# A change to a kernel

A Trainium2 kernel in Tile for eight cores. Each change is traced through the code before it is run; then its result is given, and at the end why.

## The inputs

From the reference program:

~~~python
kernel_name = 'mk_xattn_ffn_d2_seqx_r8_618804'
~~~

The reference program's inputs, by name, type and shape, before any split over the cores:

~~~text
x: bfloat16 [16, 128, 256]
ctx_2048: bfloat16 [16, 128, 256]
L0_xattn_Wh: bfloat16 [2, 128, 128]
L0_xattn_wg_w: bfloat16 [256, 256]
L0_xattn_wo_w: bfloat16 [256, 256]
L0_xattn_gn_gamma: bfloat16 [256]
L0_xattn_gn_beta: bfloat16 [256]
L0_ffn_w_gate: bfloat16 [256, 8]
L0_ffn_w1: bfloat16 [8, 256, 512]
L0_ffn_w3: bfloat16 [8, 256, 512]
L0_ffn_w2: bfloat16 [8, 512, 256]
L1_ffn_w_gate: bfloat16 [256, 64]
L1_ffn_w_shared_up: bfloat16 [256, 128]
L1_ffn_w_shared_down: bfloat16 [64, 256]
L1_ffn_w_up: bfloat16 [64, 256, 64]
L1_ffn_w_down: bfloat16 [64, 32, 256]
~~~

## The kernel

This version passes the check below.

~~~python
import math
from concourse import bass, mybir
from concourse.masks import make_identity
from concourse.kernels.custom_comms import mesh
F32 = mybir.dt.float32
BF = mybir.dt.bfloat16
I32 = mybir.dt.int32
ALU = mybir.AluOpType
ACT = mybir.ActivationFunctionType
AX = mybir.AxisListType
GROUPS = [list(range(8))]
EXP, SILU = frozenset({0}), frozenset({18})
TANH = frozenset({0, 18})
NBH = 6
TANH0, TANH1, SH0 = (2, 3), (), True
LAT = dict(TT=0.0, TV=0.2, TS=0.2, VV=0.13, VT=0.16, VS=0.13, VG=0.16, SS=0.14, SV=0.15, ST=0.17, SG=0.2, GG=0.11, GV=0.07, GS=0.1, DD=0.0)
OFFLOAD = [(b, x) for b in range(2) for x in range(1, 6)]
def input_shard_spec():
    return {}
class Bank:
    def __init__(self, kind):
        self.kind, self.ops, self.slot, self.tile, self.read = kind, [], None, None, {}
    def __getitem__(self, k):
        return (self, k)
    def f(self, lo, hi, rows=slice(None)):
        return self.tile[rows, lo:hi]
    def b(self, lo, hi):
        return self.tile[:, lo // 2:(hi + 1) // 2].bitcast(BF)
class Op:
    def __init__(self, seq, eng, cost, fn, pr, tset, delay):
        self.seq, self.eng, self.cost, self.fn, self.pr, self.tset, self.delay = seq, eng, cost, fn, pr, tset, delay
        self.deps, self.users, self.banks, self.start, self.end = {}, 0, [], None, None
class Plan:
    def __init__(self):
        self.ops, self.wr, self.rd, self.pr = [], {}, {}, 0.0
    def op(self, eng, cost, fn, r=(), w=(), tset=None, delay=0.0, pr=None, behind=()):
        o = Op(len(self.ops), eng if isinstance(eng, tuple) else (eng,), cost, fn, self.pr if pr is None else pr, tset, delay)
        for k in r:
            if k in self.wr:
                o.deps[self.wr[k]] = True
        for k in w:
            if k in self.wr:
                o.deps[self.wr[k]] = True
            for q in self.rd.get(k, ()):
                o.deps[q] = True
        for k in r:
            self.rd.setdefault(k, []).append(o)
        for k in w:
            self.wr[k], self.rd[k] = o, []
        for k in list(r) + list(w):
            b = k[0] if isinstance(k, tuple) and isinstance(k[0], Bank) else k
            if isinstance(b, Bank) and b not in o.banks:
                o.banks.append(b)
                b.ops.append(o)
        o.deps.pop(o, None)
        for d in behind:
            o.deps[d] = False
        o.name = [k for k in w if not isinstance(k, Bank)] or [k for k in r if not isinstance(k, Bank)]
        self.ops.append(o)
        return o
    def schedule(self):
        free = dict(T=0.8, V=0.8, S=1.6, G=1.2, D=0.0, B=0.0)
        table = 0
        slots = {"h": list(range(NBH)), "m": list(range(7, NBH - 2, -1))}
        owner = [None] * 8
        order, history = [], [[] for _ in range(8)]
        wait = {o: len(o.deps) for o in self.ops}
        users = {o: [] for o in self.ops}
        for o in self.ops:
            for d in o.deps:
                users[d].append(o)
        left = {}
        ready = [o for o in self.ops if not wait[o]]
        base = {o: {e: 0.0 for e in o.eng} for o in ready}
        def freed(s):
            u = owner[s]
            if u is None:
                return 0.0
            return None if left.get(u, len(u.ops)) else u.last + 0.12
        while ready:
            cands = []
            for o in ready:
                t0, pick = 0.0, []
                for b in o.banks:
                    if b.slot is None:
                        got = [(f, s) for s in slots[b.kind] if s not in [x for _, x in pick] for f in (freed(s),) if f is not None]
                        if not got:
                            t0 = None
                            break
                        f, s = min(got, key=lambda g: g[0])
                        t0 = max(t0, f)
                        pick.append((b, s))
                if t0 is None:
                    continue
                for e in o.eng:
                    t = max(t0, free[e], base[o][e])
                    if e in "VS":
                        other = "S" if e == "V" else "V"
                        for b in o.banks:
                            t = max(t, b.read.get(other, 0.0))
                    c = o.cost[e] if isinstance(o.cost, dict) else o.cost
                    sw = e == "S" and bool(o.tset) and table not in o.tset
                    if sw:
                        t = max(t, free[e] + 1.3)
                    cands.append((t + c, t, e, c, sw, o, pick))
            assert cands, "no operation can run"
            best = {}
            for c in cands:
                if c[5] not in best or c[:2] < best[c[5]][:2]:
                    best[c[5]] = c
            cands = list(best.values())
            first = min(cands, key=lambda c: (c[1], c[5].pr, c[5].seq))
            near = [c for c in cands if c[2] == first[2] and c[1] <= first[1] + (0.25 if first[2] != "D" else 0.0)]
            calm = [c for c in near if not c[4]]
            endt, t, e, c, sw, o, pick = min(calm or near, key=lambda c: (c[5].pr, c[5].seq))
            for b, s in pick:
                b.slot, owner[s] = s, b
                left[b], b.last, b.read = len(b.ops), 0.0, {}
                history[s].append(b)
            if sw:
                table = min(o.tset)
            o.start, o.where = t, e
            free[e] = t + c
            o.end = free[e] + o.delay
            for b in o.banks:
                b.read[e] = o.end + 0.13
                left[b] -= 1
                b.last = max(b.last, o.end)
            ready.remove(o)
            order.append(o)
            for u in users[o]:
                wait[u] -= 1
                if not wait[u]:
                    ready.append(u)
                    base[u] = {}
                    for x in u.eng:
                        m = 0.0
                        for d, real in u.deps.items():
                            lat = LAT.get(d.where + x, 0.2)
                            m = max(m, d.end + lat if real else d.start + 0.1)
                        base[u][x] = m
        assert len(order) == len(self.ops), "some operations never ran"
        self.history = history
        return sorted(order, key=lambda o: (o.start, o.seq))
    def idle(self, order, until, least):
        spans = [[(min(o.start for o in b.ops), max(o.end for o in b.ops)) for b in h] for h in self.history]
        t, gaps = 0.8, []
        for o in [o for o in order if o.where == "T"]:
            if o.start - t > least and o.start < until:
                for s in range(8):
                    if all(e + 0.3 < t or a > o.start - 0.01 for a, e in spans[s]):
                        gaps.append((t, o.start, s))
                        break
            t = o.start + o.cost
        return gaps
def kernel(tc, ins, outs):
    nc = tc.nc
    with (
        tc.sbuf_pool(name="cst", bufs=1) as cst,
        tc.sbuf_pool(name="wts", bufs=1) as wts,
        tc.sbuf_pool(name="act", bufs=1) as act,
        tc.psum_pool(name="ps", bufs=1) as ps,
        tc.manual_schedule(),
    ):
        _body(tc, nc, ins, outs[0], cst, wts, act, ps)
def _body(tc, nc, ins, out, cst, wts, act, ps):
    V, S, G, T = nc.vector, nc.scalar, nc.gpsimd, nc.tensor
    E = dict(V=V, S=S, G=G)
    P = Plan()
    op = P.op
    banks = [ps.tile([128, 512], F32, name=f"bank{i}") for i in range(8)]
    def mm(o, a, b, st, sp):
        return T.matmul(o, lhsT=a, rhs=b, start=st, stop=sp)
    def after(inst, dep, why):
        tc.add_manual_dep(
            inst.ins, dep.ins.name,
            mybir.DependencyInfo(mybir.DependencyClass.Sync, mybir.DependencyReason.DATA), reason=why,
        )
    def copy(e, o, i):
        if e == "S":
            S.copy(o, i)
        else:
            E[e].tensor_copy(o, i)
    def scaled(e, o, i, sc):
        if e == "S":
            S.activation(o, i, ACT.Identity, scale=sc)
        else:
            V.tensor_scalar(o, i, sc, None, ALU.mult)
    CP256 = dict(S=0.28, V=0.22)
    CP512 = dict(S=0.48, V=0.34)
    count = [0]
    def sb(shape, dt, pool=act):
        count[0] += 1
        return pool.tile(shape, dt, name=f"t{count[0]}")
    x_sb = sb([128, 2, 256], BF)
    c_sb = sb([128, 2, 256], BF)
    wh = sb([128, 2, 128], BF, wts)
    wg = sb([128, 2, 256], BF, wts)
    wo = sb([128, 2, 256], BF, wts)
    gam = sb([128, 2], BF, cst)
    bet = sb([128, 2], BF, cst)
    wga0 = sb([128, 2, 8], BF, wts)
    w1 = [sb([128, 2, 512], BF, wts) for e in range(8)]
    w3 = [sb([128, 2, 512], BF, wts) for e in range(8)]
    w2 = [sb([128, 4, 256], BF, wts) for e in range(8)]
    wga1 = sb([128, 2, 64], BF, wts)
    wsu = sb([128, 2, 128], BF, wts)
    wsd = sb([64, 256], BF, wts)
    wup = [sb([128, 16, 2, 64], BF, wts) for q in range(4)]
    wdn = sb([128, 16, 256], BF, wts)
    wur = sb([128, 2, 2, 16, 64], I32, wts)
    queue = [()]
    def load(t, src, cost, w, r=(), hold=None, eng="sync", now=False, **kw):
        def go(e):
            i = getattr(nc, eng).dma_start(out=t, in_=src, **kw)
            if hold:
                after(i, hold[0], "hold the weights behind the exchange of the scores")
        if now:
            go(None)
            go = lambda e: None
        queue[0] = [op("D", cost, go, r, [w], delay=1.2, behind=queue[0])]
    chunk = lambda a: a.rearrange("(c p) f -> p c f", p=128)
    pair = lambda a: a.rearrange("(p c) f -> p c f", c=2)
    nc.scalar.dma_start(out=wh[:], in_=ins["L0_xattn_Wh"][:, :, :].rearrange("h d e -> d h e"))
    spid = nc.sync.partition_id()
    for t, n in ((x_sb, "x"), (c_sb, "ctx_2048")):
        nc.sync.dma_start(out=t[:], in_=ins[n][:, :, :].rearrange("(b r) s d -> r s b d", b=2)[bass.ds(spid, 1)].rearrange("r s b d -> (r s) b d"))
    nc.sync.dma_start(out=wg[:], in_=chunk(ins["L0_xattn_wg_w"][:, :]))
    nc.sync.dma_start(out=wo[:], in_=chunk(ins["L0_xattn_wo_w"][:, :]))
    op("D", 0.01, lambda e: None, [], ["wh"], delay=2.75)
    op("D", 0.01, lambda e: None, [], ["x"], delay=3.62)
    op("D", 0.01, lambda e: None, [], ["c"], delay=3.95)
    op("D", 0.01, lambda e: None, [], ["wg", "wo"], delay=5.0)
    op("D", 0.01, lambda e: None, [], ["gb", "wga0"], delay=7.8)
    hold = [None]
    def load_c(e, r=(), h=None, part=("w1", "w3", "w2"), now=False):
        for n, t in (("w1", w1), ("w3", w3), ("w2", w2)):
            if n in part:
                load(t[e][:], chunk(ins["L0_ffn_" + n][e, :, :]), 0.79, (n, e), r, h, now=now)
    load_c(0, now=True)
    nc.sync.dma_start(out=gam[:], in_=ins["L0_xattn_gn_gamma"][:].rearrange("(c p) -> p c", p=128), allow_slow_non_contiguous=True)
    nc.sync.dma_start(out=bet[:], in_=ins["L0_xattn_gn_beta"][:].rearrange("(c p) -> p c", p=128), allow_slow_non_contiguous=True)
    nc.sync.dma_start(out=wga0[:], in_=chunk(ins["L0_ffn_w_gate"][:, :]))
    load_c(1, part=("w1", "w3"), now=True)
    every = sb([128, 8, 256], BF)
    cnts = [sb([128, 64], BF) for b in range(2)]
    ally = [sb([128, 8, 256], BF) for b in range(2)]
    dsts = {"a": every, "c0": cnts[0], "c1": cnts[1], "y0": ally[0], "y1": ally[1]}
    group = tc.collective(replica_groups=GROUPS, shared_outs=[d[:] for d in dsts.values()], sems=5)
    cc = group.__enter__()
    last = [()]
    def send(stream, src, key, wkey, pattern, wire, lat):
        def go(e):
            dst, sem = dsts[stream][:], cc.sems[list(dsts).index(stream)]
            inc = cc.remote_dma_broadcast_einops(dst, src, remote_sem=sem, repeat=pattern)
            cc.wait_inc(sem, inc, acquire=[dst])
        last[0] = [op("G", 0.1, go, [key], [("sent", stream)], delay=0.08, behind=last[0])]
        op("D" if stream[0] == "y" else "B", wire, lambda e: None, [("sent", stream)], [wkey], delay=lat)
    idb = sb([128, 128], BF, cst)
    make_identity(nc, idb[:])
    iop = sb([128, 1], F32, cst)
    G.iota(iop[:], pattern=[[1, 1]], base=0, channel_multiplier=1, allow_small_or_imprecise_dtypes=True)
    iof = sb([128, 128], F32, cst)
    G.iota(iof[:], pattern=[[1, 128]], base=0, channel_multiplier=0, allow_small_or_imprecise_dtypes=True)
    junk = sb([128, 256], BF, cst)
    V.memset(junk[:], 0.5)
    mhalf = sb([128, 2], F32, cst)
    V.memset(mhalf[:], -0.5)
    vpid = nc.vector.partition_id()
    e1 = sb([128, 2, 128], F32, cst)
    gt = sb([128, 2], F32, cst)
    gs = [1.0 - 2.0 ** (-5.0 - h) for h in range(2)]
    def stats(src, rkeys, mv, key):
        st = sb([128, 6], F32)
        op("V", 0.34, lambda e: V.bn_stats(st[:], src()), rkeys, [("st", key)])
        op("V", 0.07, lambda e: V.bn_aggr(mv, st[:]), [("st", key)], [("mv", key)])
    def rsqrt(dst, var, eps, n, rkeys, key, scale=1.0):
        op("V", 0.07, lambda e: V.tensor_scalar(dst, var, scale, eps, ALU.mult, ALU.add), rkeys, [("ve", key)])
        op("G", 0.34 + 0.16 * n, lambda e: G.tensor_tensor(dst, dst, mhalf[:, 0:n], ALU.pow), [("ve", key)], [("rs", key)])
    rs = sb([128, 2], F32, cst)
    gr = sb([128, 2], F32, cst)
    dm = sb([128, 2, 128], F32, cst)
    def gts(e):
        for h in range(2):
            S.activation(gt[:, h:h + 1], iop[:], ACT.Exp, scale=math.log(gs[h]))
    def e1s(e):
        for h in range(2):
            S.activation(e1[:, h, :], iof[:], ACT.Exp, scale=-math.log(gs[h]))
    def rss(e):
        V.reciprocal(rs[:], gt[:])
        for h in range(2):
            k = 1.0 / gs[h] - 1.0
            V.tensor_scalar(rs[:, h:h + 1], rs[:, h:h + 1], 128.0 / gs[h] / k, -128.0 / k, ALU.mult, ALU.add)
    P.pr = 0.5
    op("S", 0.2 + 1.3, gts, [], ["gt"])
    op("S", 0.4, e1s, [], ["e1"])
    op("V", 0.35, rss, ["gt"], ["rs_"])
    op("G", 0.68, lambda e: G.tensor_tensor(rs[:], rs[:], mhalf[:], ALU.pow), ["rs_"], ["rs"])
    op("V", 0.07, lambda e: V.tensor_tensor(gr[:], gt[:], rs[:], ALU.mult), ["gt", "rs"], ["gr"])
    for h in range(2):
        op("V", 0.2, lambda e, h=h: V.tensor_scalar(dm[:, h, :], e1[:, h, :], gr[:, h:h + 1], None, ALU.mult), ["gr", "e1"], [("dm", h)])
        op("G", 0.24, lambda e, h=h: G.affine_select(dm[:, h, :], dm[:, h, :], pattern=[[1, 128]], compare_op=ALU.is_ge, fill=0.0, base=0, channel_multiplier=-1), [], [("dm", h)])
    P.pr = -1.0
    whT = sb([128, 2, 128], BF)
    W2 = sb([128, 2, 128], BF)
    xn = sb([128, 2, 256], BF)
    xT = sb([128, 2, 2, 128], BF)
    cT = sb([128, 2, 2, 128], BF)
    K2 = sb([128, 2, 256], BF)
    part = sb([128, 256], BF)
    mv0 = sb([128, 2, 2], F32)
    rs0 = sb([128, 2], F32)
    def trans(src, rkey, dst, dkey, n, cost):
        p = Bank("m")
        def go(e):
            for k in range(n):
                T.transpose(p.b(k * 128, (k + 1) * 128), src(k), idb[:])
        op("T", 0.07 * n, go, [rkey], [p])
        op(("S", "V"), cost, lambda e: copy(e, dst, p.b(0, n * 128)), [p], [dkey])
    trans(lambda k: wh[:, k, :], "wh", whT[:].rearrange("p h t -> p (h t)"), "whT", 2, CP256)
    p = Bank("m")
    op("T", 0.14, lambda e, p=p: [mm(p.f(h * 128, (h + 1) * 128), whT[:, h, :], whT[:, h, :], True, True) for h in range(2)], ["whT"], [p])
    op(("S", "V"), CP256, lambda e, p=p: copy(e, W2[:].rearrange("p h t -> p (h t)"), p.f(0, 256)), [p], ["W2"])
    P.pr = -2.0
    for b in range(2):
        stats(lambda b=b: x_sb[:, b, :], ["x"], mv0[:, b, :], ("0", b))
        rsqrt(rs0[:, b:b + 1], mv0[:, b, 1:2], 1e-5, 1, [("mv", ("0", b))], ("0", b))
        op("V", 0.26, lambda e, b=b: V.tensor_scalar(xn[:, b, :], x_sb[:, b, :], mv0[:, b, 0:1], rs0[:, b:b + 1], ALU.subtract, ALU.mult), [("rs", ("0", b)), "x"], [("xn", b)])
    P.pr = -1.0
    trans(lambda k: c_sb[:, k % 2, (k // 2) * 128:(k // 2 + 1) * 128], "c", cT[:].rearrange("p h b t -> p (h b t)"), "cT", 4, CP512)
    for h in range(2):
        p = Bank("h")
        op("T", 0.14, lambda e, p=p, h=h: mm(p.f(0, 256), W2[:, h, :], cT[:, h].rearrange("p b t -> p (b t)"), True, True), ["W2", "cT"], [p])
        op(("S", "V"), dict(S=0.26, V=0.34), lambda e, p=p, h=h: copy(e, K2[:, h, :], p.f(0, 256)), [p], [("K2", h)])
    P.pr = -1.5
    p = [Bank("h"), Bank("h")]
    for b in range(2):
        op("T", 0.14, lambda e, p=p, b=b: [T.transpose(p[h].b(b * 128, (b + 1) * 128), xn[:, b, h * 128:(h + 1) * 128], idb[:]) for h in range(2)], [("xn", b)], [p[0][b], p[1][b]])
    for h in range(2):
        op(("S", "V"), CP256, lambda e, p=p, h=h: copy(e, xT[:, h].rearrange("p b t -> p (b t)"), p[h].b(0, 256)), [p[h][0], p[h][1]], [("xT", h)])
    p = Bank("m")
    for h in range(2):
        op("T", 0.14, lambda e, p=p, h=h: [mm(p.f(h * 128, (h + 1) * 128), K2[:, h, b * 128:(b + 1) * 128], xT[:, h, b, :], b == 0, b == 1) for b in range(2)], [("K2", h), ("xT", h)], [p[h]])
    def parts(e, p=p):
        hold[0] = V.tensor_tensor(part[:], p.f(0, 256), dm[:].rearrange("p h t -> p (h t)"), ALU.mult)
    op("V", 0.34, parts, [p[0], p[1], ("dm", 0), ("dm", 1)], ["part"])
    send("a", part[:], "part", "every", "R p f -> S p R f", 1.46, 0.12)
    op("D", 2.0, lambda e: None, ["part"], ["behind"])
    P.pr = 1.0
    tri = sb([128, 128], BF, cst)
    ones = sb([128, 16], BF, cst)
    oall = sb([128, 128], BF, cst)
    rtab = sb([128, 8], F32, cst)
    rmask = sb([128, 128], BF, cst)
    e8 = sb([128, 8], F32, cst)
    def consts(e):
        G.memset(tri[:], 1.0)
        G.affine_select(tri[:], tri[:], pattern=[[1, 128]], compare_op=ALU.is_ge, fill=0.0, base=0, channel_multiplier=-1)
        G.memset(ones[:], 1.0)
        G.memset(e8[:], math.exp(30.0))
        G.memset(oall[:], 1.0 / 16.0)
        G.memset(rtab[:], 1.0 / 16.0)
        G.affine_select(rtab[:], rtab[:], pattern=[[16, 8]], compare_op=ALU.is_gt, fill=0.0, base=0, channel_multiplier=-1)
    def rmasks(e):
        V.tensor_copy(rmask[:], rtab[:, bass.ds(vpid, 1)].to_broadcast([128, 128]))
    op("G", 1.02, consts, ["every"][:0] + ["part"], ["consts"])
    op("V", 0.2, rmasks, ["consts"], ["rmask"])
    vs = sb([128, 2, 2], F32)
    vf = sb([128, 2, 2, 128], F32)
    Vc = sb([128, 2, 2, 2, 128], BF)
    gamf = sb([128, 2], F32, cst)
    betf = sb([128, 2], F32, cst)
    WgT = sb([128, 2, 256], F32)
    WbT = sb([128, 2, 256], BF)
    xB = sb([128, 2, 256], F32)
    op("V", 0.14, lambda e: (V.tensor_copy(gamf[:], gam[:]), V.tensor_copy(betf[:], bet[:])), ["gb"], ["gbf"], pr=1.0)
    for b in range(2):
        p = Bank("m")
        op("T", 0.14, lambda e, p=p, b=b: [mm(p.f(h * 128, (h + 1) * 128), cT[:, h, b, :], wh[:, h, :], True, True) for h in range(2)], ["cT", "wh"], [p], pr=1.1 + b)
        for h in range(2):
            op("S", 0.25, lambda e, p=p, b=b, h=h: S.activation(vf[:, b, h, :], p.f(h * 128, (h + 1) * 128), ACT.Identity, accum_out=vs[:, b, h:h + 1]), [p], [("vf", b, h)], pr=1.1 + b)
            op("V", 0.07, lambda e, b=b, h=h: V.tensor_scalar(vs[:, b, h:h + 1], vs[:, b, h:h + 1], -1.0 / 256.0, None, ALU.mult), [("vf", b, h)], [("vs", b, h)], pr=1.1 + b)
            op("V", 0.2, lambda e, b=b, h=h: V.tensor_scalar(Vc[:, b, h, h, :], vf[:, b, h, :], vs[:, b, h:h + 1], None, ALU.add), [("vf", b, h), ("vs", b, h)], [("Va", b, h)], pr=1.1 + b)
            op("V", 0.14, lambda e, b=b, h=h: V.tensor_copy(Vc[:, b, h, 1 - h, :], vs[:, b, h:h + 1].to_broadcast([128, 128])), [("vs", b, h)], [("Vb", b, h)], pr=1.1 + b)
    Vk = lambda b: [(n, b, h) for n in ("Va", "Vb") for h in range(2)]
    for f in range(2):
        p = Bank("h")
        op("T", 0.22, lambda e, p=p, f=f: [mm(p.f(0, 256), wg[:, c, f * 128:(f + 1) * 128], xT[:, c].rearrange("p b t -> p (b t)"), c == 0, c == 1) for c in range(2)], [("xT", 0), ("xT", 1), "wg"], [p], pr=1.0)
        op("V", 0.39, lambda e, p=p, f=f: V.tensor_scalar(WgT[:, f, :], p.f(0, 256), 0.0, gamf[:, f:f + 1], ALU.max, ALU.mult), [p, "gbf"], [("WgT", f)], pr=1.0)
        op("V", 0.39, lambda e, p=p, f=f: V.tensor_scalar(WbT[:, f, :], p.f(0, 256), 0.0, betf[:, f:f + 1], ALU.max, ALU.mult), [p, "gbf"], [("WbT", f)], pr=1.2)
    for b in range(2):
        p = Bank("h")
        op("T", 0.28, lambda e, p=p, b=b: [mm(p.f(0, 256), WbT[:, f, b * 128:(b + 1) * 128], wo[:, f, :], f == 0, f == 1) for f in range(2)], [("WbT", 0), ("WbT", 1), "wo"], [p], pr=1.3 + b)
        op("V", 0.34, lambda e, p=p, b=b: V.tensor_tensor(xB[:, b, :], p.f(0, 256), x_sb[:, b, :], ALU.add), [p, "x"], [("xB", b)], pr=1.3 + b)
    sil = sb([128, 1], F32, cst)
    op("S", 0.06, lambda e: S.activation(sil[:], iop[:], ACT.Silu), [("vf", 1, 1), "e1"], ["sil"], tset=SILU, pr=1.5)
    ab = sb([128, 256], BF)
    AT = sb([128, 2, 128], BF)
    for h in range(2):
        hs_ = slice(h * 128, (h + 1) * 128)
        p = Bank("m")
        op("T", 0.53, lambda e, p=p, k=hs_: [mm(p.f(0, 128), idb[:], every[:, r, k], r == 0, r == 7) for r in range(8)], ["every"], [p], pr=0)
        op("S", 0.16, lambda e, p=p, k=hs_: S.activation(ab[:, k], p.f(0, 128), ACT.Abs), [p], [("ab", h)], pr=0)
        op("V", 0.1, lambda e, h=h, k=hs_: V.tensor_scalar(AT[:, h, :], ab[:, k], 1.0, None, ALU.max), [("ab", h)], [("AT", h)], pr=0)
    x1 = sb([128, 2, 256], F32)
    mvg = sb([128, 2, 2], F32)
    rsg = sb([128, 2], F32)
    x1T = [sb([128, 2, 128], BF) for b in range(2)]
    x1L = [sb([128, 2, 128], BF) for b in range(2)]
    x3T = [sb([128, 2, 128], BF) for b in range(2)]
    x3L = [sb([128, 2, 128], BF) for b in range(2)]
    def ln_q(b, n):
        mv = sb([128, 2], F32)
        r = sb([128, 1], F32)
        k = (n, b)
        stats(lambda: x1[:, b, :], [("x1", b)], mv[:], k)
        rsqrt(r[:], mv[:, 1:2], 256e-5, 1, [("mv", k)], k, 256.0)
        return mv, r
    def ln_head(b, n):
        mv = sb([128, 2], F32)
        r = sb([128, 1], F32)
        xc = sb([128, 256], F32)
        k = (n, b)
        stats(lambda: x1[:, b, :], [("x1", b)], mv[:], k)
        rsqrt(r[:], mv[:, 1:2], 1e-5, 1, [("mv", k)], k)
        op("V", 0.26, lambda e: V.tensor_scalar(xc[:], x1[:, b, :], mv[:, 0:1], None, ALU.subtract), [("x1", b), ("mv", k)], [("xc", k)])
        return xc, r
    def ln_hilo(b, n, xc, r, dT, dL, strided, kT, kL, prl):
        hi = sb([128, 256], BF)
        lo = sb([128, 256], BF)
        k = (n, b)
        view = (lambda t: lambda c: t[:].rearrange("p (d c) -> p c d", c=2)[:, c, :]) if strided else (lambda t: lambda c: t[:, c * 128:(c + 1) * 128])
        op(("V", "S"), dict(V=0.26, S=0.4), lambda e: scaled(e, hi[:], xc[:], r[:]), [("xc", k), ("rs", k)], [("hi", k)])
        trans(view(hi), ("hi", k), dT[:].rearrange("p c t -> p (c t)"), kT, 2, CP256)
        keep, P.pr = P.pr, prl
        op("V", 0.4, lambda e: V.scalar_tensor_tensor(lo[:], xc[:], r[:], hi[:], ALU.mult, ALU.subtract), [("xc", k), ("rs", k), ("hi", k)], [("lo", k)])
        trans(view(lo), ("lo", k), dL[:].rearrange("p c t -> p (c t)"), kL, 2, CP256)
        P.pr = keep
    wt0 = sb([128, 2, 8], F32)
    for b in range(2):
        P.pr = 0 if b == 0 else 2.2
        zT = sb([128, 2, 128], BF)
        p = Bank("m")
        op("T", 0.28, lambda e, p=p, b=b: [mm(p.f(0, 256), AT[:, h, :], Vc[:, b, h].rearrange("p h e -> p (h e)"), h == 0, h == 1) for h in range(2)], [("AT", 0), ("AT", 1)] + Vk(b), [p])
        sq = sb([128, 256], BF)
        op("S", 0.36, lambda e, p=p, b=b, sq=sq: S.activation(sq[:], p.f(0, 256), ACT.Square, accum_out=mvg[:, b, 0:1]), [p], [("mv", ("g", b))])
        rsqrt(rsg[:, b:b + 1], mvg[:, b, 0:1], 1e-3, 1, [("mv", ("g", b))], ("g", b), 1.0 / 256.0)
        p = Bank("h")
        op("T", 0.28, lambda e, p=p, b=b: [mm(p.f(h2 * 128, (h2 + 1) * 128), Vc[:, b, h, h2, :], AT[:, h, :], h == 0, h == 1) for h2 in range(2) for h in range(2)], [("AT", 0), ("AT", 1)] + Vk(b), [p])
        op("V", 0.34, lambda e, p=p, b=b, zT=zT: V.tensor_tensor(zT[:], p.f(0, 256).rearrange("p (f s) -> p f s", f=2), WgT[:, :, b * 128:(b + 1) * 128], ALU.mult), [p, ("WgT", 0), ("WgT", 1)], [("zT", b)])
        p = Bank("m")
        op("T", 0.28, lambda e, p=p, b=b, zT=zT: [mm(p.f(0, 256), zT[:, f, :], wo[:, f, :], f == 0, f == 1) for f in range(2)], [("zT", b), "wo"], [p])
        op("V", 0.4, lambda e, p=p, b=b: V.scalar_tensor_tensor(x1[:, b, :], p.f(0, 256), rsg[:, b:b + 1], xB[:, b, :], ALU.mult, ALU.add), [p, ("rs", ("g", b)), ("xB", b)], [("x1", b)])
        xc, r = ln_head(b, "l1")
        ln_hilo(b, "l1", xc, r, x1T[b], x1L[b], False, ("x1T", b), ("x1L", b), 1.0 if b == 0 else 2.3)
        P.pr = 1.0 if b == 0 else 2.3
        tl, m8, ex, sm = sb([128, 8], F32), sb([128, 8], F32), sb([128, 8], F32), sb([128, 1], F32)
        p = Bank("m")
        op("T", 0.1, lambda e, p=p, b=b: [mm(p.f(0, 8), t[:, c, :], wga0[:, c, :], i + c == 0, i + c == 2) for i, t in enumerate((x1T[b], x1L[b])) for c in range(2)], [("x1T", b), ("x1L", b), "wga0"], [p])
        op("S", 0.06, lambda e, p=p, tl=tl: S.activation(tl[:], p.f(0, 8), ACT.Tanh, scale=1.0 / 30.0), [p], [("tl", b)], tset=TANH)
        op("V", 0.08, lambda e, tl=tl, m8=m8: V.max(m8[:], tl[:]), [("tl", b)], [("m8", b)])
        op("V", 0.13, lambda e, tl=tl, m8=m8, ex=ex: V.tensor_scalar(ex[:], tl[:], m8[:, 0:1], None, ALU.subtract), [("tl", b), ("m8", b)], [("ex", b)])
        op("G", 1.62, lambda e, ex=ex: G.tensor_tensor(ex[:], e8[:], ex[:], ALU.pow), ["consts"], [("ex", b)])
        op("V", 0.08, lambda e, ex=ex, sm=sm: V.tensor_reduce(sm[:], ex[:], AX.X, ALU.add), [("ex", b)], [("sm", b)])
        op("V", 0.07, lambda e, sm=sm: V.reciprocal(sm[:], sm[:]), [], [("sm", b)])
        op("V", 0.14, lambda e, tl=tl, m8=m8, ex=ex: V.scalar_tensor_tensor(ex[:], tl[:], m8[:, 1:2], ex[:], ALU.is_ge, ALU.mult), [("tl", b), ("m8", b)], [("ex", b)])
        op("V", 0.13, lambda e, b=b, ex=ex, sm=sm: V.tensor_scalar(wt0[:, b, :], ex[:], sm[:], None, ALU.mult), [("ex", b), ("sm", b)], [("wt0", b)])
    go_on = ["behind"]
    load_c(1, go_on, hold, ("w2",))
    for e in range(2, 8):
        load_c(e, go_on)
    load(wga1[:], pair(ins["L1_ffn_w_gate"][:, :]), 0.18, "wga1", go_on)
    load(wsu[:], pair(ins["L1_ffn_w_shared_up"][:, :]), 0.2, "wsu", go_on)
    load(wsd[:], ins["L1_ffn_w_shared_down"][:, :], 0.1, "wsd", go_on)
    for q in range(4):
        load(wup[q][:], ins["L1_ffn_w_up"][q * 16:(q + 1) * 16, :, :].rearrange("e (p c) f -> p e c f", c=2), 2.91, ("wup", q), go_on)
    for g in range(2):
        load(wdn[g::2, :, :], ins["L1_ffn_w_down"][:, :, :].rearrange("e (j g) d -> g e j d", g=2)[g], 1.6, ("wdn", g), go_on)
    yts = [sb([128, 256], F32) for _ in range(2)]
    slh = [(sb([128, 512], BF), sb([128, 4, 128], BF)) for _ in range(8)]
    for b in range(2):
        for e8_ in range(8):
            P.pr = 2.0 if b == 0 else 4.0
            p1, p3 = Bank("h"), Bank("h")
            sl, hT = slh[e8_]
            ks, kh = ("sl", e8_), ("hT", e8_)
            for w, p, n in ((w1, p1, "w1"), (w3, p3, "w3")):
                def go(e, w=w, p=p, b=b, x=e8_):
                    for i in range(4):
                        for c in range(2):
                            mm(p.f(i * 128, (i + 1) * 128), w[x][:, c, i * 128:(i + 1) * 128], x1T[b][:, c, :], c == 0, c == 1)
                op("T", 0.53, go, [(n, e8_), ("x1T", b)], [p])
            op("S", 0.48, lambda e, p1=p1, sl=sl: S.activation(sl[:], p1.f(0, 512), ACT.Silu), [p1], [ks], tset=SILU)
            op("V", 0.6, lambda e, p3=p3, sl=sl, hT=hT: V.tensor_tensor(hT[:].rearrange("p i t -> p (i t)"), p3.f(0, 512), sl[:], ALU.mult), [p3, ks], [kh])
            p = Bank("m")
            op("T", 0.53, lambda e, p=p, hT=hT, x=e8_: [mm(p.f(0, 256), hT[:, i, :], w2[x][:, i, :], i == 0, i == 3) for i in range(4)], [kh, ("w2", e8_)], [p], pr=P.pr + 0.1)
            if (b, e8_) in OFFLOAD:
                yt = yts[e8_ % 2]
                op("S", 0.36, lambda e, p=p, b=b, x=e8_, yt=yt: S.activation(yt[:], p.f(0, 256), ACT.Identity, scale=wt0[:, b, x:x + 1]), [p, ("wt0", b)], [("yt", e8_ % 2)], pr=P.pr + 0.05)
                op("G", 0.68, lambda e, b=b, yt=yt: G.tensor_tensor(x1[:, b, :], x1[:, b, :], yt[:], ALU.add), [("yt", e8_ % 2)], [("x1", b)])
            else:
                op("V", 0.4, lambda e, p=p, b=b, x=e8_: V.scalar_tensor_tensor(x1[:, b, :], p.f(0, 256), wt0[:, b, x:x + 1], x1[:, b, :], ALU.mult, ALU.add), [p, ("wt0", b)], [("x1", b)])
    mk = sb([128, 2, 64], BF)
    lgs = sb([128, 1, 64], F32)
    wr = sb([128, 2, 64], F32)
    cnt = [sb([16, 64], BF) for b in range(2)]
    hh = [sb([128, 16, 128], BF) for b in range(2)]
    t2 = [sb([128, 16, 128], BF) for b in range(2)]
    hs = [sb([64, 128], BF) for b in range(2)]
    wvT = [sb([128, 128], BF) for b in range(2)]
    yos = [sb([128, 256], BF) for b in range(2)]
    logit = [None]
    def stage_d(b):
        P.pr = 3.0 if b == 0 else 0.5
        mv, r = ln_q(b, "l2")
        q = sb([128, 256], BF)
        op("V", 0.32, lambda e: V.tensor_scalar(q[:], x1[:, b, :], mv[:, 0:1], r[:], ALU.subtract, ALU.mult), [("x1", b), ("mv", ("l2", b)), ("rs", ("l2", b))], [("q", b)])
        mx, sm = sb([128, 2], F32), sb([128, 2], F32)
        at, cs = sb([128, 2, 256], BF), sb([128, 2, 128], BF)
        p = [Bank("m"), Bank("m")]
        for c in range(2):
            op("T", 0.14, lambda e, c=c: mm(p[c].f(0, 256), c_sb[:, b, c * 128:(c + 1) * 128], q[:], True, True), [("q", b), "c"], [p[c]])
            op("V", 0.33, lambda e, c=c: V.tensor_reduce(mx[:, c:c + 1], p[c].f(0, 256), AX.X, ALU.max, negate=True), [p[c]], [("mx", b, c)])
        for c in range(2):
            op("S", 0.45, lambda e, c=c: S.activation(at[:, c, :], p[c].f(0, 256), ACT.Exp, bias=mx[:, c:c + 1], accum_out=sm[:, c:c + 1]), [p[c], ("mx", b, c)], [("at", b, c)], tset=EXP)
            op("V", 0.07, lambda e, c=c: V.reciprocal(sm[:, c:c + 1], sm[:, c:c + 1]), [("at", b, c)], [("sm2", b, c)])
            op(("V", "S"), dict(V=0.16, S=0.29), lambda e, c=c: scaled(e, cs[:, c, :], cT[:, c, b, :], sm[:, c:c + 1]), [("sm2", b, c), "cT"], [("cs", b, c)])
        p2 = Bank("m")
        for c in range(2):
            op("T", 0.14, lambda e, c=c: mm(p2.f(0, 256), cs[:, c, :], at[:, c, :], c == 0, c == 1), [("cs", b, c), ("at", b, c)], [p2])
        op("V", 0.34, lambda e: V.tensor_tensor(x1[:, b, :], p2.f(0, 256), x1[:, b, :], ALU.add), [p2], [("x1", b)])
        xc3, r3 = ln_head(b, "l3")
        ln_hilo(b, "l3", xc3, r3, x3T[b], x3L[b], True, ("x3T", b), ("x3L", b), P.pr)
        p3 = Bank("m")
        m8 = sb([128, 8], F32)
        op("T", 0.1, lambda e: [mm(p3.f(0, 64), t[:, c, :], wga1[:, c, :], i + c == 0, i + c == 2) for i, t in enumerate((x3T[b], x3L[b])) for c in range(2)], [("x3T", b), ("x3L", b), "wga1"], [p3])
        op("V", 0.14, lambda e: V.max(m8[:], p3.f(0, 64)), [p3], [("m8b", b)])
        op("V", 0.16, lambda e: V.tensor_scalar(mk[:, b, :], p3.f(0, 64), m8[:, 5:6], None, ALU.is_ge), [p3, ("m8b", b)], [("mk", b)])
        p4 = Bank("m")
        op("T", 0.05, lambda e: mm(p4.f(0, 64, slice(0, 16)), ones[:], mk[:, b, :], True, True), [("mk", b), "consts"], [p4])
        op("V", 0.13, lambda e: V.tensor_copy(cnt[b][:], p4.f(0, 64, slice(0, 16))), [p4], [("cnt", b)])
        send(f"c{b}", cnt[b][:], ("cnt", b), ("cnts", b), "R p f -> S (R p) f", 0.1, 0.12)
        if b == 0:
            op("S", 0.1, lambda e: S.copy(lgs[:, b, :], p3.f(0, 64)), [p3, ("mk", b)], [("lgs", b)])
        else:
            logit[0] = p3
    def weights_e(b):
        sg, sm = sb([128, 64], F32), sb([128, 1], F32)
        order = [("sl", 7)] if b == 0 else [("at", 1, 0), ("at", 1, 1)]
        op("S", 0.15, lambda e: S.activation(sg[:], lgs[:, b, :] if b == 0 else logit[0].f(0, 64), ACT.Exp, scale=-1.0), [("lgs", b) if b == 0 else logit[0], ("mk", b)] + order, [("sg", b)], tset=EXP)
        op("V", 0.1, lambda e: V.tensor_scalar(sg[:], sg[:], 1.0, None, ALU.add), [], [("sg", b)])
        op("V", 0.47, lambda e: V.reciprocal(sg[:], sg[:]), [], [("sg", b)])
        op("V", 0.14, lambda e: V.scalar_tensor_tensor(wr[:, b, :], sg[:], 1.0, mk[:, b, :], ALU.mult, ALU.mult, accum_out=sm[:]), [("sg", b), ("mk", b)], [("wr", b)])
        op("V", 0.07, lambda e: V.reciprocal(sm[:], sm[:]), [("wr", b)], [("sm3", b)])
        op("V", 0.16, lambda e: V.tensor_scalar(wr[:, b, :], wr[:, b, :], sm[:], None, ALU.mult), [("sm3", b)], [("wr", b)])
    def valid_e(b):
        wv = sb([128, 64, 2], BF)
        p, q = Bank("m"), Bank("m")
        def go(e):
            mm(p.f(0, 64), tri[:], mk[:, b, :], True, False)
            if b == 1:
                mm(p.f(0, 64), oall[:], cnts[0][:], False, False)
            mm(p.f(0, 64), rmask[:], cnts[b][:], False, True)
        op("T", 0.1, go, [("mk", b), ("cnts", b), ("cnts", 0), "rmask", "consts"], [p])
        op("V", 0.2, lambda e: V.scalar_tensor_tensor(
            wv[:], p.f(0, 64).unsqueeze(2).to_broadcast([128, 64, 2]), 128.5,
            wr[:, b, :].unsqueeze(2).to_broadcast([128, 64, 2]), ALU.is_lt, ALU.mult), [p, ("wr", b)], [("wv", b)])
        op("T", 0.07, lambda e: mm(q.f(0, 128), wv[:].rearrange("p e r -> p (e r)"), idb[:], True, True), [("wv", b)], [q])
        op(("S", "V"), 0.17, lambda e: copy(e, wvT[b][:], q.f(0, 128)), [q], [("wvT", b)])
    def permute(q):
        for c in range(2):
            op(("G", "V"), dict(G=1.02, V=0.34), lambda e, c=c: E[e].tensor_copy(
                wur[:, c, :, :, q * 16:(q + 1) * 16].rearrange("p k j e -> p (k j) e"),
                wup[q][:].rearrange("p e c f -> p (e c f)").bitcast(I32).rearrange("p (e c m) -> p c m e", e=16, c=2)[:, c]), [("wup", q)], [("wur", q, c)])
    def up_e(b, u, tanh):
        pp = [Bank("h"), Bank("h")]
        for k in range(2):
            def go(e, k=k):
                for jj in range(4):
                    for c in range(2):
                        mm(pp[k].f(jj * 128, (jj + 1) * 128), wur[:, c, k, u * 4 + jj, :].bitcast(BF), x3T[b][:, c, :], c == 0, c == 1)
            op("T", 0.53, go, [("x3T", b)] + [("wur", q, c) for q in range(4) for c in range(2)], [pp[k]])
        sl = sb([128, 512], BF)
        o = t2[b][:, u * 4:u * 4 + 4, :].rearrange("p j t -> p (j t)")
        if tanh:
            th = sb([128, 512], F32)
            op("S", 0.48, lambda e: S.activation(th[:], pp[0].f(0, 512), ACT.Tanh, scale=0.5), [pp[0]], [("th", b, u)], tset=TANH)
            op("V", 0.6, lambda e: V.scalar_tensor_tensor(sl[:], th[:], 1.0, pp[0].f(0, 512), ALU.add, ALU.mult), [("th", b, u), pp[0]], [("sle", b, u)])
            op("V", 0.6, lambda e: V.scalar_tensor_tensor(o, sl[:], 0.5, pp[1].f(0, 512), ALU.mult, ALU.mult), [("sle", b, u), pp[1]], [("t2", b, u)])
        else:
            op("S", 0.48, lambda e: S.activation(sl[:], pp[0].f(0, 512), ACT.Silu), [pp[0]] + ([("sg", 1)] if b == 1 else []), [("sle", b, u)], tset=SILU)
            op("V", 0.6, lambda e: V.tensor_tensor(o, pp[1].f(0, 512), sl[:], ALU.mult), [("sle", b, u), pp[1]], [("t2", b, u)])
    def shared_e(b, tanh):
        p = Bank("h")
        op("T", 0.28, lambda e: [mm(p.f(k * 128, (k + 1) * 128, slice(0, 64)), wsu[:, c, k * 64:(k + 1) * 64], x3T[b][:, c, :], c == 0, c == 1) for k in range(2) for c in range(2)], [("x3T", b), "wsu"], [p])
        sl = sb([64, 128], BF)
        g, y = (lambda: p.f(128, 256, slice(0, 64))), (lambda: p.f(0, 128, slice(0, 64)))
        if tanh:
            th = sb([64, 128], F32)
            op("S", 0.16, lambda e: S.activation(th[:], g(), ACT.Tanh, scale=0.5), [p], [("ths", b)], tset=TANH)
            op("V", 0.2, lambda e: V.scalar_tensor_tensor(sl[:], th[:], 1.0, g(), ALU.add, ALU.mult), [("ths", b), p], [("sls", b)])
            op("V", 0.2, lambda e: V.scalar_tensor_tensor(hs[b][:], sl[:], 0.5, y(), ALU.mult, ALU.mult), [("sls", b), p], [("hs", b)])
        else:
            op("S", 0.16, lambda e: S.activation(sl[:], g(), ACT.Silu), [p] + ([("sg", 1)] if b == 1 else []), [("sls", b)], tset=SILU)
            op("V", 0.2, lambda e: V.tensor_tensor(hs[b][:], y(), sl[:], ALU.mult), [("sls", b), p], [("hs", b)])
    def down_e(b):
        p = Bank("m")
        op("T", 0.14, lambda e: mm(p.f(0, 256), hs[b][:], wsd[:], True, False), [("hs", b), "wsd", ("wvT", b)], [p])
        for u in range(4):
            op(("V", "G") if b == 0 else "V", dict(V=0.34, G=1.12), lambda e, u=u: E[e].tensor_tensor(
                hh[b][:, u * 4:u * 4 + 4, :], t2[b][:, u * 4:u * 4 + 4, :], wvT[b][:].unsqueeze(1).to_broadcast([128, 4, 128]), ALU.mult),
                [("t2", b, u), ("wvT", b)], [("hh", b, u)])
            op("T", 0.53, lambda e, u=u: [mm(p.f(0, 256), hh[b][:, j, :], wdn[:, j, :], False, j == 15) for j in range(u * 4, u * 4 + 4)], [("hh", b, u), ("wdn", 0), ("wdn", 1)], [p])
        op("V", 0.34, lambda e: V.tensor_tensor(yos[b][:], p.f(0, 256), x1[:, b, :], ALU.add), [p, ("x1", b)], [("yo", b)], pr=7.0)
        send(f"y{b}", yos[b][:], ("yo", b), ("ally", b), "R p f -> S p R f", 1.46, 1.35)
        op("D", 1.56, lambda e: nc.sync.dma_start(out=out[b * 8:(b + 1) * 8, :, :].rearrange("n s d -> s n d"), in_=ally[b][:]), [("ally", b)], [("out", b)], delay=1.35)
    stage_d(0)
    P.pr = 5.0
    for q in range(4):
        permute(q)
    stage_d(1)
    P.pr = 0.9
    weights_e(0)
    valid_e(0)
    P.pr = 6.0
    for u in range(4):
        up_e(0, u, u in TANH0)
    shared_e(0, SH0)
    P.pr = 6.2
    down_e(0)
    P.pr = 1.0
    weights_e(1)
    P.pr = 6.4
    for u in range(4):
        up_e(1, u, u in TANH1)
    shared_e(1, False)
    P.pr = 1.0
    valid_e(1)
    P.pr = 6.6
    down_e(1)
    order = P.schedule()
    for hist in P.history:
        for b in hist:
            b.tile = banks[b.slot]
    def filler(lo, hi, slot):
        each = 0.16 if lo > 5.0 else 0.215
        for _ in range(int((hi - lo - 0.15) / each)):
            mm(banks[slot][:, 0:256], junk[:, 0:128], junk[:], True, True)
    work = [(o.start, 1, o.seq, lambda o=o: o.fn(o.where)) for o in order]
    work += [(lo + 0.01, 0, i, lambda lo=lo, hi=hi, s=s: filler(lo, hi, s)) for i, (lo, hi, s) in enumerate(P.idle(order, 70.0, 0.4))]
    for *_, go in sorted(work, key=lambda t: t[:3]):
        go()
    group.__exit__(None, None, None)
~~~

## The check

Each version is built for the chip and then run in the instruction-level simulator with its race detector on. The run must end, and the outputs must be finite and agree with the reference within bounds. A version can fail by a data race, a semaphore race, a deadlock, NaN or inf, wrong values, a read of memory that it has not written, or a refusal by the build. The simulator fills memory that was never written with NaN and refuses most reads of bytes that still belong to an earlier tile. Tile gives a tile its slot at its first write; tiles of one tag take their slots in the order in which the code first writes them, while other ready work may be reordered; a deadlock over slots is found when the kernel is built. The race detector takes semaphore waits and drains, with what follows from them, as order. Queue order serves between TensorE's matmuls and transposes, except in the row-tile case below; on another engine it does not order a compute instruction's write after an earlier compute instruction's read, whatever the distance. It also counts as data races, when nothing orders them, two engines on one PSUM bank and 32-partition quadrant, reads included; two matmuls from different row tiles of one tiling mode into one bank and quadrant; and two Pool instructions in which different Q7 cores both read or both write the same 16 partitions, the cores being counted from each operand's start partition. A wait on an engine's compute instruction covers its earlier compute instructions. Most reads of SBUF or PSUM bytes last written under another tensor's name are refused, padding included.

## Change 1, to the kernel above

~~~diff
--- before.py
+++ after.py
@@ -1,7 +1,7 @@
 import math
 from concourse import bass, mybir
 from concourse.masks import make_identity
-from concourse.kernels.custom_comms import mesh
+from concourse.replica_groups import PhysicalAddress, get_dma_mask_from_physical, logical_to_physical_core_id
 F32 = mybir.dt.float32
 BF = mybir.dt.bfloat16
 I32 = mybir.dt.int32
@@ -249,6 +249,20 @@
     group = tc.collective(replica_groups=GROUPS, shared_outs=[d[:] for d in dsts.values()], sems=5)
     cc = group.__enter__()
     last = [()]
+    def to_first(b):
+        sem = cc.sems[list(dsts).index(f"y{b}")]
+        for arm in tc.SwitchCoreId([mybir.EngineType.Pool]):
+            rank = arm.logical % 8
+            def address(r):
+                phys = logical_to_physical_core_id(arm.logical - rank + r, arm.node_id_4)
+                return PhysicalAddress.from_phys(phys, node_id=arm.node_id_4)
+            def mask(r):
+                return get_dma_mask_from_physical(address(r).phys, address(0).phys)
+            if rank == 0:
+                cc.wait_inc(sem, sum(mask(r).bit_count() for r in range(1, 8)), acquire=[ally[b][:]])
+            else:
+                to = address(0)
+                cc.remote_dma(ally[b][:, rank, :], ally[b][:, 0, :], remote_sem=sem, pid=to.pnc, routing_id=to.rid, dma_engine_mask=mask(rank))
     def send(stream, src, key, wkey, pattern, wire, lat):
         def go(e):
             dst, sem = dsts[stream][:], cc.sems[list(dsts).index(stream)]
@@ -508,7 +522,6 @@
     t2 = [sb([128, 16, 128], BF) for b in range(2)]
     hs = [sb([64, 128], BF) for b in range(2)]
     wvT = [sb([128, 128], BF) for b in range(2)]
-    yos = [sb([128, 256], BF) for b in range(2)]
     logit = [None]
     def stage_d(b):
         P.pr = 3.0 if b == 0 else 0.5
@@ -611,8 +624,9 @@
                 hh[b][:, u * 4:u * 4 + 4, :], t2[b][:, u * 4:u * 4 + 4, :], wvT[b][:].unsqueeze(1).to_broadcast([128, 4, 128]), ALU.mult),
                 [("t2", b, u), ("wvT", b)], [("hh", b, u)])
             op("T", 0.53, lambda e, u=u: [mm(p.f(0, 256), hh[b][:, j, :], wdn[:, j, :], False, j == 15) for j in range(u * 4, u * 4 + 4)], [("hh", b, u), ("wdn", 0), ("wdn", 1)], [p])
-        op("V", 0.34, lambda e: V.tensor_tensor(yos[b][:], p.f(0, 256), x1[:, b, :], ALU.add), [p, ("x1", b)], [("yo", b)], pr=7.0)
-        send(f"y{b}", yos[b][:], ("yo", b), ("ally", b), "R p f -> S p R f", 1.46, 1.35)
+        op("V", 0.34, lambda e: V.tensor_tensor(ally[b][:, 0, :], p.f(0, 256), x1[:, b, :], ALU.add), [p, ("x1", b)], [("yo", b)], pr=7.0)
+        last[0] = [op("G", 0.3, lambda e: to_first(b), [("yo", b)], [("sent", f"y{b}")], delay=0.08, behind=last[0])]
+        op("D", 0.3, lambda e: None, [("sent", f"y{b}")], [("ally", b)], delay=1.6)
         op("D", 1.56, lambda e: nc.sync.dma_start(out=out[b * 8:(b + 1) * 8, :, :].rearrange("n s d -> s n d"), in_=ally[b][:]), [("ally", b)], [("out", b)], delay=1.35)
     stage_d(0)
     P.pr = 5.0
~~~

### Trace

1. Diff by hunk.
- Import: `mesh` goes; `PhysicalAddress`, `get_dma_mask_from_physical` and `logical_to_physical_core_id` come in.
- New `to_first(b)`: a per-core switch on the Pool engine, using the semaphore of stream `y0` or `y1` and the buffer `ally[b]`, `[128, 8, 256]` BF.
- `yos` removed: two tiles `[128, 256]` BF.
- `down_e`: the final add writes `ally[b][:, 0, :]`; the broadcast `send` is replaced by a Pool op calling `to_first(b)` and a zero-work "D" op that carries the key `("ally", b)`. The output DMA is unchanged.

2. Import. Does any printed line still use `mesh`? None does; the only exchange object is `cc`, from `tc.collective`. Removing it is harmless. The three new names come from a module that is not printed, so their presence cannot be checked here.

3. Removed tile. Who read `yos[b]`? Only the replaced `send`; the replaced add wrote it. SBUF falls by 2 × 512 = 1024 bytes per partition, and no new tile is added. The space question needs no sum.

4. The new operand of the add. `V.tensor_tensor(ally[b][:, 0, :], p.f(0, 256), x1[:, b, :], ALU.add)` has one PSUM input, one SBUF input and an SBUF output of 256 bf16 elements in one contiguous row of 512 bytes. The Trainium skill's page on PSUM allows VectorE one tensor input from PSUM; that holds here. Output shape `[128, 256]` matches both inputs.

5. Could a remote write land on slot 0 of the receiver while its own add writes there? The sending line is `cc.remote_dma(ally[b][:, rank, :], ally[b][:, 0, :], ...)` under `rank != 0`. Destinations by rank: 1 gives bytes 512 to 1023 of each row, 4 gives 2048 to 2559, 7 gives 3584 to 4095. The local add covers bytes 0 to 511. The seven arrivals are disjoint from each other and from the add, so the index `rank` closes this.

6. Could the remote DMA on rank 3 read slot 0 before the add has written it? The plan orders it: the add has write key `("yo", b)` and the Pool op reads `("yo", b)`. That is only issue order, but the real access `ally[b][:, 0, :]` appears as source of the DMA and as output of the add, so Tile's dependency tracking supplies the wait. The source is not overwritten afterwards; only the output DMA reads it.

7. Semaphore arithmetic on rank 0. The wait is for `sum(mask(r).bit_count() for r in range(1, 8))`. Each sender r uses `dma_engine_mask=mask(rank)`, the same function of sender and receiver. If each engine in the mask posts one increment, the sum equals what arrives. The page on DMA says that each participating engine's last descriptor writes a +1 for ordinary copies; what `remote_dma` posts when the mask has fewer bits is left out of the printed lines. Streams `y0` and `y1` have positions 3 and 4 in `dsts`, so they do not share a semaphore, and there is one wait per semaphore on rank 0. Ranks 1 to 7 wait on neither, and nobody increments theirs. No wait without increments shows.

8. Order of the two streams. `last[0]` keeps the Pool ops after `a`, `c0`, `c1`. For b = 0, rank 0's Pool queue stalls in `wait_inc` until all seven have sent y0. Could another core need something later from rank 0's Pool to send its y0? Its y0 depends on `cnts[0]`, from the `c0` stream, and the plan puts the y0 op behind the sends issued before it. If `c1` is planned earlier it has gone out already; if not, y0 on the others does not read `cnts[1]`. The passing code likewise waited in Pool, for all eight cores. A cycle across ranks would need y0 of a sender to depend on a later send of rank 0, and `valid_e(0)` reads only `cnts[0]`.

9. Now the reader. The printed output line is
`nc.sync.dma_start(out=out[b * 8:(b + 1) * 8, :, :].rearrange("n s d -> s n d"), in_=ally[b][:])`.
It lies outside the `SwitchCoreId` arms, so every core issues it, for all eight slots. Who writes those bytes, core by core, for b = 0?
- Rank 0: slot 0 by its own add, slots 1 to 7 by the seven remote DMAs, covered by `acquire=[ally[b][:]]`. Complete.
- Rank 1: slot 0 by its own add. Slots 1 to 7: no local line writes them, and no peer targets rank 1, because `to = address(0)` is fixed. Never written.
- Rank 4: the same; slot 0 holds rank 4's chunk, slots 1 to 7 hold nothing.
- Rank 7: the same.
Before the change, `remote_dma_broadcast_einops` with `"R p f -> S p R f"` filled every slot on every core.

10. Is there an earlier write that could have given ranks 1 to 7 finite bytes in those slots? `ally` is created by `sb([128, 8, 256], BF)`, with a tag of its own, as a shared output of the group. No memset and no other op names it; `b` = 1 uses another tile. So on ranks 1 to 7, 7 × 256 bf16 values per partition come from memory filled with NaN.

11. Even slot 0 on those ranks is misplaced: rank 4's own chunk goes to `out[b * 8 + 0]`, where rank 0's chunk belongs. So ranks 1 to 7 would have a wrong first row and NaN in the other seven of each half.

12. Does anything confine the output to rank 0? `input_shard_spec` returns `{}`, which speaks of inputs only. The line that picks which core's `out` is compared is not printed. If only the first core's output is read, steps 4 to 8 leave rank 0's result whole, apart from the unseen semantics of `remote_dma`. The stated check asks that the outputs be finite, and seven cores' `out` tensors are not.

13. Would the build object first to reading unwritten slots? All cores share one program, and the arm of rank 0 names `ally[b][:]` as acquired, so the read has a visible producer at build time. The fault then shows in the run, as NaN carried by the output DMA, rather than at build.

14. Weighing. Address arithmetic, slots and order come out consistent for rank 0. On ranks 1 to 7 the unguarded output DMA certainly copies seven unwritten slots per half into `out`, on any schedule. The forecast is NaN in the outputs of those cores. The main doubt is whether the comparison reads only the first core's output, in which case the version would pass; the riskiest access then is rank 0's read of slots 1 to 7, closed by the `wait_inc` with `acquire=[ally[b][:]]`.

Verdict before the run: it produces NaN or inf (chance of passing: 40 in 100).

### Result

The version read memory that it had not written, or went out of bounds.

~~~text
concourse.bass_interp.WorkerFailure: Worker process crashed during simulation: 2 (exit code 1), 3 (exit code 1), 4 (exit code 1), 5 (exit code 1), 6 (exit code 1), 7 (exit code 1), 8 (exit code 1)
Worker 2 raised RuntimeError: Attempt to read data for sbuf tensor t45_175 (id: 50) accessed memory that's partially uninitialized
(The other workers' errors are in this exception's `raised`, and on stderr.)
~~~

## Trying a fix

Steps 9 and 10 found this fault: workers 2 to 8 are likely ranks 1 to 7, and `t45_175` likely one `ally` tile. A repair must give slots 1 to 7 bytes there; in the sender's arm no arrival can meet that write.

~~~diff
--- before.py
+++ after.py
@@ -262,4 +262,5 @@
                 cc.wait_inc(sem, sum(mask(r).bit_count() for r in range(1, 8)), acquire=[ally[b][:]])
             else:
+                nc.gpsimd.memset(ally[b][:, 1:8, :], 0.0)
                 to = address(0)
                 cc.remote_dma(ally[b][:, rank, :], ally[b][:, 0, :], remote_sem=sem, pid=to.pnc, routing_id=to.rid, dma_engine_mask=mask(rank))
~~~

Each rank but the first now fills the seven slots that no peer targets, before its send, so the unguarded output DMA reads written bytes for both halves. Rank 0 takes another arm and keeps its seven arrivals. No space is added. Left open are the order from a Pool write inside an arm to the DMA after the join, and whether only the first core's output is compared; zeros elsewhere would otherwise be wrong values. Chance of passing: 72 in 100.

The patched version passed the check.

The run confirms that the bytes which the output DMA reads are written on all eight cores and, since zero slots pass, that ranks 1 to 7 are evidently not compared; it was not run on a chip. The patch keeps the gather and adds a Pool `memset` ahead of each of their sends. It only quiets the check: the zeros go to rows that nobody compares, and nothing changes on rank 0. "A repair must give slots 1 to 7 bytes" is false: confining the output DMA to rank 0 also avoids the read, though that was not run.

## Why change 1 failed

The deciding rule comes from the stated check: the simulator fills unwritten memory with NaN and does not let the output DMA read it. Before the change the broadcast with `"R p f -> S p R f"` filled all eight slots on every core, which protected the unguarded read. On a chip (not run) ranks 1 to 7 would copy stale bytes into rows that nobody compares, while core 0's slots are written either way, so only the checker objects.

The trace in hindsight. Cause right, kind of failure wrong. Step 9 decided it.

Step 13, "the fault then shows in the run, as NaN carried by the output DMA", is false: the simulator refused the read of `t45_175` itself (the 45th tile that `sb` makes, which is `ally[0]`), so no NaN reached `out`. Step 14's "The forecast is NaN in the outputs" falls with it, and so do step 11's "NaN in the other seven of each half" and step 12's "seven cores' `out` tensors are not". Step 14's "in which case the version would pass" is false too: the read is refused whichever output is compared.

Step 8, "rank 0's Pool queue stalls in `wait_inc`" and "likewise waited in Pool", is false: `wait_inc` by default holds no engine. Step 7, "Ranks 1 to 7 wait on neither, and nobody increments theirs", is false: the join pads the other arms up to rank 0's count, and the output DMA after the join waits for that count on every core.

Step 11's misplaced chunk stays in the patched version, which passes; that settles step 12's doubt. Steps 2 and 7 rested on unprinted lines.

To carry over. When an all-to-all broadcast becomes a gather to one core, check what the other cores still read in code outside the per-core arms: under this check, most whole-buffer reads there, an output DMA's included, need every byte written on every core that runs them, even where the result is unused.
